# A change to a kernel

A Trainium2 kernel in Tile for eight cores. Each change is traced through the code before it is run; then its result is given, and at the end why.

## The inputs

From the reference program:

~~~python
kernel_name = 'mk_conv_preact_d2_conv_nchw64_r2_66e8d2'
~~~

The reference program's inputs, by name, type and shape, before any split over the cores:

~~~text
x: bfloat16 [16, 32, 64, 64]
L0_conv_w: bfloat16 [32, 32, 3, 3]
L0_conv_b: bfloat16 [32]
L0_conv_w_child: bfloat16 [32, 32, 3, 3]
L0_conv_b_child: bfloat16 [32]
L0_conv_gate: bfloat16 [1]
L1_conv_dictionary: bfloat16 [512, 256]
~~~

## The kernel

This version passes the check below. Parts that the changes do not touch are left out, as marked.

~~~python
import numpy as np
import concourse.tile as tile
from concourse import bass, mybir
from concourse.alu_op_type import AluOpType as A
from concourse.libnrt import PhysicalAddress, get_dma_mask_from_physical, logical_to_physical_core_id
ACT = mybir.ActivationFunctionType
F32 = mybir.dt.float32
BF = mybir.dt.bfloat16
FR = mybir.dt.float32r
X = mybir.AxisListType.X
KMAX = 5
DEPS = 1e-5
def input_shard_spec():
    return {"x": (("core_a", "core_b", "hbm"), None, None, None)}
def _phys(logical, node_id_4):
    return logical_to_physical_core_id(logical, node_id_4, trn_type="TRN2")
def _mask(src, dst):
    return get_dma_mask_from_physical(src, dst)
def _consts():
    p = np.arange(128)
    ident = np.eye(128, dtype=np.float32)
    mean4 = (p[:, None] % 32 == p[None, :] % 32).astype(np.float32) * 0.25
    m32 = (p[:, None] % 32 == np.arange(32)[None, :]).astype(np.float32)
    return np.ascontiguousarray(np.concatenate([ident, mean4, m32], axis=1))
class Plan:
    GAP = {"DD": 0.13, "PP": 0.0, "AA": 0.1, "GG": 0.1, "DP": 0.28, "AP": 0.18, "DA": 0.15, "AD": 0.16}
    WINDOW = 0.08
    def __init__(self):
        self.tasks, self.lead = {}, {}
    def add(self, name, engine, dur, deps, fn, lead=0.0):
        self.lead[name] = lead
        assert name not in self.tasks and all(d in self.tasks for d in deps), (name, deps)
        self.tasks[name] = (engine, dur, tuple(deps), fn)
    def gap(self, a, b):
        return self.GAP.get(a + b, 0.2)
    def emit(self, filler=None):
        names = list(self.tasks)
        tail = {}
        for nm_ in reversed(names):
            tail.setdefault(nm_, 0.0)
            engine, dur, deps, _ = self.tasks[nm_]
            for d in deps:
                de = self.tasks[d][0]
                step = tail[nm_] + (min(dur) if isinstance(dur, tuple) else dur) + self.gap(de[0], engine[0])
                tail[d] = max(tail.get(d, 0.0), step)
        free = {"D": 0.0, "P": 0.9, "A": 0.0, "G": 0.0}
        end, where, left = {}, {}, set(names)
        while left:
            options = []
            for nm_ in left:
                engine, dur, deps, _ = self.tasks[nm_]
                if any(d in left for d in deps):
                    continue
                durs = dur if isinstance(dur, tuple) else (dur,)
                best = None
                for e, du in zip(engine, durs):
                    start = max([free[e]] + [end[d] + self.gap(where[d], e) for d in deps])
                    if best is None or start + du < best[0] + best[2]:
                        best = (start, e, du)
                options.append((best, nm_))
            first = min(o[0][0] for o in options)
            near = [o for o in options if o[0][0] <= first + self.WINDOW]
            (start, e, du), nm_ = max(near, key=lambda o: (tail[o[1]] + self.lead[o[1]], o[1]))
            if e == "P" and filler:
                while start - free["P"] > 0.16 and filler(end, free["P"]):
                    free["P"] += 0.131
            self.tasks[nm_][3](e) if len(self.tasks[nm_][0]) > 1 else self.tasks[nm_][3]()
            free[e] = end[nm_] = start + du
            where[nm_] = e
            left.remove(nm_)
def kernel(tc: tile.TileContext, ins: dict, outs: list) -> None:
    nc = tc.nc
    V, S, P, T = nc.vector, nc.scalar, nc.gpsimd, nc.tensor
    x = ins["x"]
    out = outs[0]
    table = nc.inline_tensor(_consts())
    ties = nc.inline_tensor((1.0 - np.arange(256) * 2.0**-22).astype(np.float32)[None])
    from contextlib import ExitStack
    with ExitStack() as es:
        cst = es.enter_context(tc.sbuf_pool(name="cst", bufs=1))
        pp = es.enter_context(tc.psum_pool(name="pp", bufs=1))
        def bank(i, dtype=F32):
            return pp.tile([128, 512 if dtype == F32 else 1024], dtype, name=f"bank{i}", tag=f"bank{i}", bufs=1)
        Hb = {(0, t): bank(t) for t in range(2)}
        xr = [cst.tile([128, 16, 64], BF, name=f"xr{n}") for n in range(2)]
        w0 = cst.tile([128, 2, 288], BF, name="w0")
        bb = cst.tile([128, 2], BF, name="bb")
        gt = cst.tile([128, 1], BF, name="gt")
        ct = cst.tile([128, 288], F32, name="ct")
        dr = cst.tile([128, 4, 256], BF, name="dr")
        nm = [cst.tile([128, 2, 256], F32, name=f"nm{n}") for n in range(2)]
        def load_w(eng, i, nm_):
            eng.dma_start(out=w0[:, i, :], in_=ins[nm_][:].rearrange("o c a b -> o (c a b)")
                          .unsqueeze(0).to_broadcast([4, 32, 288]))
        def load_x(eng, n):
            src = x[n]
            eng.dma_start(out=xr[n][:].rearrange("p a b -> p (a b)"),
                          in_=bass.AP(src.tensor, src.offset, [[64, 4], [256, 512], [1, 64]]))
# ... lines 99 to 109 left out
        ident = ct[:, 0:128]
        mean4 = ct[:, 128:256]
        m32 = ct[:, 256:288]
        x1 = [cst.tile([128, 16, 64], F32, name=f"x1_{n}") for n in range(2)]
        z = [cst.tile([128, 2, 4, 4, 32], FR, name=f"z{n}") for n in range(2)]
        Dn = cst.tile([128, 4, 256], FR, name="Dn")
        DT = cst.tile([128, 2, 4, 4, 32], BF, name="DT")
        Ghi = cst.tile([128, 2, 256], BF, name="Ghi")
        Glo = cst.tile([128, 2, 256], BF, name="Glo")
        with ExitStack() as es2:
            st = es2.enter_context(tc.sbuf_pool(name="st", bufs=1))
            py = [[bank(2 + 2 * n + h)[:].rearrange("p (a b) -> p a b", a=8) for h in range(2)] for n in range(2)]
            wz = st.tile([128, 512], BF, name="wz")
            V.memset(wz[:], 0.0)
            epsb = cst.tile([128, 1], F32, name="epsb")
            V.memset(epsb[:], 1e-5)
            ones1 = cst.tile([128, 128], F32, name="ones1")
            V.memset(ones1[:], 1.0)
            dummy = st.tile([128, 1], F32, name="dummy")
            S.activation(dummy[:], epsb[:], ACT.Sigmoid)
            Wx = st.tile([128, 2, 3, 4, 32], FR, name="Wx")
            W = st.tile([128, 3, 4, 32], FR, name="W3")
            V.memset(W[:].bitcast(F32), 0.0)
            V.memset(Wx[:].bitcast(F32), 0.0)
            xn = [st.tile([128, 18, 68], FR, name=f"xn{n}") for n in range(2)]
# ... lines 135 to 140 left out
            def warm(count):
                for _ in range(count):
                    T.matmul(pw, wz[:, 0:128], wz[:], start=True, stop=True)
            bs = {k: st.tile([128, 2, 6], F32, name=f"bs{k}") for k in ("a0", "a1", "b0", "b1")}
            aff = {}
            def stats(k, h):
                n = int(k[1])
                src = xr[n][:, 8 * h:8 * h + 8, :] if k[0] == "a" else py[n][h]
                V.bn_stats(out=bs[k][:, h, :], in_=src.rearrange("p a b -> p (a b)"))
            def aggr(k):
                mv = st.tile([128, 2], F32, name="mv_" + k)
                V.bn_aggr(out=mv[:], in_=bs[k][:].rearrange("p a b -> p (a b)"))
                aff[k] = [mv]
            def second(k):
                mv = aff[k][0]
                V.scalar_tensor_tensor(out=mv[:, 1:2], in0=mv[:, 0:1], scalar=mv[:, 0:1], in1=mv[:, 1:2],
                                       op0=A.mult, op1=A.add)
            def gather4(k):
                pm = bank(2 if k == "b1" else 6)[:, 0:2]
                T.matmul(pm, mean4, aff[k][0][:], start=True, stop=True)
                aff[k].append(pm)
            def var_a(k):
                ms = st.tile([128, 2], F32, name="ms_" + k)
                V.tensor_copy(ms[:], aff[k][1])
                aff[k].append(ms)
            def var_b(k):
                ms = aff[k][2]
                nv = st.tile([128, 1], F32, name="nv_" + k)
                V.scalar_tensor_tensor(out=nv[:], in0=ms[:, 0:1], scalar=ms[:, 0:1], in1=ms[:, 1:2],
                                       op0=A.mult, op1=A.subtract)
                aff[k].append(nv)
            def var_c(k):
                ve = st.tile([128, 1], F32, name="ve_" + k)
                V.tensor_scalar(out=ve[:], in0=aff[k][3][:], scalar1=-1.0, scalar2=0.0, op0=A.mult, op1=A.max)
                S.activation(ve[:], ve[:], ACT.Sqrt, bias=epsb[:])
                aff[k].append(ve)
            def rstd(k):
                rs = st.tile([128, 1], F32, name="rs_" + k)
                V.reciprocal(out=rs[:], in_=aff[k][4][:])
                aff[k].append(rs)
            def shift(k):
                nb = st.tile([128, 1], F32, name="nb_" + k)
                V.scalar_tensor_tensor(out=nb[:], in0=aff[k][2][:, 0:1], scalar=-1.0, in1=aff[k][5][:],
                                       op0=A.mult, op1=A.mult)
                aff[k].append(nb)
            def norm_x(n, eng, lo, hi):
                rs, nb = aff[f"a{n}"][5:7]
                if eng is S:
                    S.activation(xn[n][:, lo + 1:hi + 1, 2:66], xr[n][:, lo:hi, :], ACT.Identity, bias=nb[:], scale=rs[:])
                else:
                    V.tensor_scalar(out=xn[n][:, lo + 1:hi + 1, 2:66], in0=xr[n][:, lo:hi, :], scalar1=rs[:],
                                    scalar2=nb[:], op0=A.mult, op1=A.add)
            def norm_z(n, h, t):
                rs, nb = aff[f"b{n}"][5:7]
                src = py[n][h].rearrange("p (g t a) (b j) -> p t g (a b) j", g=2, t=2, j=4)[:, t]
                dst = z[n][:, t, :, 2 * h:2 * h + 2].rearrange("p j g r -> p g r j")
                if h == 0:
                    S.activation(dst, src, ACT.Identity, bias=nb[:], scale=rs[:])
                else:
                    V.tensor_scalar(out=dst, in0=src, scalar1=rs[:], scalar2=nb[:], op0=A.mult, op1=A.add)
            def conv_x(n, h):
                T.matmul(py[n][h], identb[:], xr[n][:, 8 * h:8 * h + 8, :], start=True, stop=False)
            def conv_mats(n, h, which):
                for m in which:
                    if m < 3:
                        T.matmul(py[n][h], W[:, m].rearrange("p a b -> p (a b)"),
                                 xn[n][:, 8 * h + 1:8 * h + 9, 1 + m:65 + m], start=False, stop=False)
                    else:
                        i, dx = (m - 3) % 2, (m - 3) // 2
                        T.matmul(py[n][h], Wx[:, i, dx].rearrange("p a b -> p (a b)"),
                                 xn[n][:, 8 * h + 2 * i:8 * h + 8 + 2 * i, 1 + dx:65 + dx],
                                 start=False, stop=m == 8)
            def correlate(n, t):
                for j in range(4):
                    T.matmul(Hb[n, t][:, 0:256], z[n][:, t, j].rearrange("p g r -> p (g r)"),
                             Dn[:, j, :], start=j == 0, stop=j == 3, skip_group_check=True)
            beff = st.tile([128, 1], F32, name="beff")
            def evacuate(n, h):
                S.activation(x1[n][:, 8 * h:8 * h + 8, :], py[n][h], ACT.Identity, bias=beff[:])
            order = tc.manual_schedule(engines={
                mybir.EngineType.PE, mybir.EngineType.DVE, mybir.EngineType.Activation, mybir.EngineType.Pool})
            order.__enter__()
            wsum = st.tile([128, 2], F32, name="wsum")
            V.tensor_reduce(out=wsum[:, 0:1], in_=w0[:, 0, :], op=A.add, axis=X, apply_absolute_value=True)
            wab = st.tile([128, 288], BF, name="wab")
            S.activation(wab[:], w0[:, 1, :], ACT.Abs, accum_out=wsum[:, 1:2])
            sg = st.tile([128, 1], F32, name="sg")
            S.activation(sg[:], gt[:], ACT.Sigmoid)
            S.activation(dummy[:], epsb[:], ACT.Sqrt)
            onesr = st.tile([128, 2], FR, name="onesr")
            S.copy(onesr[:], ones1[:, 0:2])
            dsq = st.tile([128, 4, 256], FR, name="dsq")
            S.activation(dsq[:].rearrange("p a b -> p (a b)"), dr[:].rearrange("p a b -> p (a b)"), ACT.Square)
            identb = cst.tile([128, 128], BF, name="identb")
# ... lines 235 to 238 left out
            sc = st.tile([128, 2], F32, name="sc")
            hs = st.tile([128, 2], F32, name="hs")
            nhs = st.tile([128, 2], F32, name="nhs")
# ... lines 242 to 246 left out
            tn = [st.tile([128, 288], BF, name=f"tn{i}") for i in range(2)]
            tq = [st.tile([128, 288], BF, name=f"tq{i}") for i in range(2)]
            def below(i):
                V.tensor_scalar(out=tn[i][:], in0=w0[:, i, :], scalar1=nhs[:, i:i + 1], scalar2=None, op0=A.is_lt)
            def ternary(i):
                V.scalar_tensor_tensor(out=tq[i][:], in0=w0[:, i, :], scalar=hs[:, i:i + 1], in1=tn[i][:],
                                       op0=A.is_gt, op1=A.subtract)
            below(1)
            aggr("a0")
            sc2 = st.tile([128, 1], F32, name="sc2")
            V.tensor_tensor(out=sc2[:], in0=sc[:, 1:2], in1=sg[:], op=A.mult)
            below(0)
            second("a0")
            conv_x(0, 0)
            conv_x(0, 1)
            gather4("a0")
            ternary(1)
            wc = st.tile([128, 288], F32, name="wc")
            S.activation(wc[:], tq[1][:], ACT.Copy, scale=sc2[:])
            ternary(0)
            var_a("a0")
            var_b("a0")
            var_c("a0")
            we = st.tile([128, 3, 3, 32], F32, name="we")
            V.scalar_tensor_tensor(out=we[:].rearrange("p a b c -> p (a b) c").rearrange("p t c -> p c t"),
                                   in0=tq[0][:].rearrange("p (c t) -> p c t", t=9), scalar=sc[:, 0:1],
                                   in1=wc[:].rearrange("p (c t) -> p c t", t=9), op0=A.mult, op1=A.add)
            rstd("a0")
            wt = st.tile([128, 3, 3, 32], F32, name="wt")
            for dy in (1, 0, 2):
                V.transpose(wt[:, 2 - dy].rearrange("p a b -> p (a b)"), we[:, dy].rearrange("p a b -> p (a b)"))
            shift("a0")
            warm(3)
            pn = bank(6)[:, 0:4].rearrange("p (a b) -> p a b", a=2)
            for c in range(2):
                for j in range(4):
                    T.matmul(pn[:, c, :], dsq[:, j, 128 * c:128 * c + 128], onesr[:],
                             start=(c == 0 and j == 0), stop=j == 3, skip_group_check=True)
            pg = bank(7)[:].rearrange("p (a b) -> p a b", a=2)
            for c in range(2):
                for j in range(4):
                    T.matmul(pg[:, c, :], dr[:, j, 128 * c:128 * c + 128], dr[:, j, :],
                             start=(c == 0 and j == 0), stop=j == 3, skip_group_check=True)
            warm(1)
            for q, eng in ((1, P), (2, S), (3, V), (0, P)):
                sl = slice(32 * q, 32 * q + 32)
                lo, hi = max(q - 1, 0), min(q + 1, 3)
                (eng.copy if eng is S else eng.tensor_copy)(
                    W[sl, :, lo:hi + 1, :], wt[sl, lo + 1 - q:hi + 2 - q].rearrange("p y x c -> p x y c"))
            P.tensor_copy(Wx[96:128, 0, :, 0, :], wt[96:128, 2])
            P.tensor_copy(Wx[0:32, 1, :, 3, :], wt[0:32, 0])
            norm_x(0, V, 0, 5)
            norm_x(0, S, 5, 9)
            nrm = st.tile([128, 2], F32, name="nrm")
            S.activation(nrm[:], pn[:, :, 0], ACT.Sqrt)
            norm_x(0, V, 9, 13)
            norm_x(0, S, 13, 16)
            conv_mats(0, 0, range(4))
            stats("a1", 0)
            stats("a1", 1)
            V.tensor_scalar(out=nrm[:], in0=nrm[:], scalar1=1e-10, scalar2=None, op0=A.add)
            aggr("a1")
            inv = st.tile([128, 2], F32, name="inv")
            V.reciprocal(out=inv[:], in_=nrm[:])
            second("a1")
            di = [st.tile([128, 128], F32, name=f"di{c}") for c in range(2)]
            for c in range(2):
                V.tensor_scalar(out=di[c][:], in0=ident, scalar1=inv[:, c:c + 1], scalar2=None, op0=A.mult)
            gather4("a1")
            conv_mats(0, 0, range(4, 6))
            pi_ = bank(6)[:, 0:256].rearrange("p (a b) -> p a b", a=2)
            for c in range(2):
                T.matmul(pi_[:, c, :], ones1[:], di[c][:], start=True, stop=True)
            conv_mats(0, 0, range(6, 9))
            conv_mats(0, 1, range(9))
            var_a("a1")
            invb = st.tile([128, 256], F32, name="invb")
            S.copy(invb[:], pi_.rearrange("p a b -> p (a b)"))
            for j in range(4):
                P.tensor_tensor(out=Dn[:, j, :], in0=dr[:, j, :], in1=invb[:], op=A.mult)
            var_b("a1")
            var_c("a1")
            stats("b0", 0)
            rstd("a1")
            shift("a1")
            V.scalar_tensor_tensor(out=beff[:], in0=bb[:, 1:2], scalar=sg[:], in1=bb[:, 0:1], op0=A.mult, op1=A.add)
            evacuate(0, 0)
            norm_x(1, V, 0, 9)
            norm_x(1, S, 9, 16)
            evacuate(0, 1)
            conv_x(1, 0)
            conv_mats(1, 0, range(4))
            stats("b0", 1)
            aggr("b0")
            second("b0")
            Gf = st.tile([128, 2, 256], F32, name="Gf")
            eb = st.tile([128, 128], BF, name="eb")
            P.tensor_scalar(out=eb[:], in0=ident, scalar1=DEPS, scalar2=None, op0=A.mult)
            def gram(c):
                V.scalar_tensor_tensor(out=Gf[:, c, :], in0=pg[:, c, :], scalar=inv[:, c:c + 1], in1=invb[:],
                                       op0=A.mult, op1=A.mult)
            gram(0)
            gather4("b0")
            conv_mats(1, 0, range(4, 9))
            conv_x(1, 1)
            conv_mats(1, 1, range(1))
            var_a("b0")
            var_b("b0")
            var_c("b0")
            gram(1)
            rstd("b0")
            shift("b0")
            om = es2.enter_context(tc.sbuf_pool(name="om", bufs=1))
            sig = [[om.tile([128, 2, 256], BF, name=f"sig{n}{k}") for k in range(KMAX)] for n in range(2)]
            At = [[om.tile([128, 2, 2, 128], BF, name=f"At{n}{k}") for k in range(KMAX)] for n in range(2)]
            GA = [om.tile([128, 2, 2, 6, 128], BF, name=f"GA{n}") for n in range(2)]
            GR = [[om.tile([128, 2, 256], FR, name=f"GR{n}{k}") for k in range(KMAX - 1)] for n in range(2)]
            mx = [om.tile([128, 2, KMAX], F32, name=f"mx{n}") for n in range(2)]
            PX = [om.tile([128, 2, KMAX, KMAX], F32, name=f"PX{n}") for n in range(2)]
            dgs = [[[om.tile([128, 128], FR, name=f"dg{n}{t}{j}") for j in range(KMAX - 1)] for t in range(2)]
                   for n in range(2)]
            dgb = [[[om.tile([128, 128], BF, name=f"db{n}{t}{j}") for j in range(KMAX)] for t in range(2)]
                   for n in range(2)]
            cf = [om.tile([128, 2, 2, 128], BF, name=f"cf{n}") for n in range(2)]
            ob = [cst.tile([128, 4, 4, 64], BF, name=f"ob{n}") for n in range(2)]
            one, two = (7, 4), (6, 5)
            for n in range(2):
                P.memset(PX[n][:], -1.0)
                P.memset(PX[n][:, :, 0, :], 0.0)
            plan = Plan()
            add = plan.add
            def glo():
                P.tensor_tensor(out=Glo[:], in0=Gf[:], in1=Ghi[:], op=A.subtract)
                for c in range(2):
                    P.tensor_tensor(out=Glo[:, c, 128 * c:128 * c + 128], in0=Glo[:, c, 128 * c:128 * c + 128],
                                    in1=eb[:], op=A.add)
            def root(k):
                ve = st.tile([128, 1], F32, name="ve_" + k)
                V.tensor_scalar(out=ve[:], in0=aff[k][3][:], scalar1=-1.0, scalar2=0.0, op0=A.mult, op1=A.max)
                aff[k].append(ve)
            def open_h1(t):
                Hb[1, t] = bank(2 + t)
                correlate(1, t)
            for t in range(2):
                for h in range(2):
                    plan.add(f"z0{h}{t}", "AD"[h], 0.45, (), lambda h=h, t=t: norm_z(0, h, t), lead=20.0)
                plan.add(f"cor0{t}", "P", 0.53, (f"z00{t}", f"z01{t}"), lambda t=t: correlate(0, t), lead=20.0)
            add("ghi", "A", 0.52, (), lambda: S.copy(Ghi[:], Gf[:]))
            add("glo", "G", 2.0, ("ghi",), glo)
            add("conv11a", "P", 1.05, (), lambda: conv_mats(1, 1, range(1, 5)))
            add("conv11", "P", 1.05, ("conv11a",), lambda: conv_mats(1, 1, range(5, 9)))
            add("stat10", "D", 0.6, (), lambda: stats("b1", 0))
            add("stat11", "D", 0.6, ("conv11",), lambda: stats("b1", 1))
            add("aggr1", "D", 0.08, ("stat10", "stat11"), lambda: aggr("b1"))
            add("second1", "D", 0.13, ("aggr1",), lambda: second("b1"))
            add("mean1", "P", 0.1, ("second1",), lambda: gather4("b1"))
            add("vara1", "D", 0.07, ("mean1",), lambda: var_a("b1"))
            add("varb1", "D", 0.07, ("vara1",), lambda: var_b("b1"))
            add("varc1", "D", 0.07, ("varb1",), lambda: root("b1"))
            add("root1", "A", 0.19, ("varc1",), lambda: S.activation(aff["b1"][4][:], aff["b1"][4][:], ACT.Sqrt,
                                                                      bias=epsb[:]))
            add("rstd1", "D", 0.08, ("root1",), lambda: rstd("b1"))
            add("shift1", "D", 0.07, ("rstd1",), lambda: shift("b1"))
            for h in range(2):
                add(f"evac1{h}", "A", 0.57, ("conv11",) if h else (), lambda h=h: evacuate(1, h))
            for t in range(2):
                for h in range(2):
                    add(f"z1{h}{t}", "AD"[h], 0.45, ("shift1",), lambda h=h, t=t: norm_z(1, h, t))
                add(f"cor1{t}", "P", 0.53, (f"z10{t}", f"z11{t}", "vara1"), lambda t=t: open_h1(t))
            vals = {}
            def correlations_t(n):
                ph = bank(two[n])[:].rearrange("p (c f) -> p c f", c=2)
                for c in range(2):
                    for j in range(4):
                        T.matmul(ph[:, c], Dn[:, j, 128 * c:128 * c + 128],
                                 z[n][:, :, j].rearrange("p t g r -> p t (g r)"),
                                 start=(c == 0 and j == 0), stop=j == 3, skip_group_check=True)
                vals["ph", n] = ph.rearrange("p c (t f) -> p (c t) f", t=2)
            def correlations_hi(n):
                S.copy(GA[n][:, :, :, 0, :].rearrange("p c t f -> p (c t) f"), vals["ph", n])
            def correlations_lo(n):
                V.tensor_tensor(out=GA[n][:, :, :, 5, :].rearrange("p c t f -> p (c t) f"), in0=vals["ph", n],
                                in1=GA[n][:, :, :, 0, :].rearrange("p c t f -> p (c t) f"), op=A.subtract)
            absH = [om.tile([128, 2, 256], F32, name=f"absH{n}") for n in range(2)]
            scr = [om.tile([128, 2, 256], F32, name=f"scr{n}") for n in range(2)]
            def magnitude(n, k, t):
                S.activation(absH[n][:, t, :], Hb[n, t][:, 0:256], ACT.Abs)
            def largest(n, k, t):
                V.tensor_tensor_reduce(out=scr[n][:, t, :], in0=absH[n][:, t, :], in1=nm[n][:, t, :],
                                       op0=A.mult, op1=A.max, scale=1.0, scalar=1e-30,
                                       accum_out=mx[n][:, t, k:k + 1])
            def onehot(n, k, t):
                V.tensor_scalar(out=sig[n][k][:, t, :], in0=scr[n][:, t, :], scalar1=mx[n][:, t, k:k + 1],
                                scalar2=None, op0=A.is_equal)
            def exclude(n, k, t):
                P.tensor_tensor(out=nm[n][:, t, :], in0=nm[n][:, t, :], in1=sig[n][k][:, t, :], op=A.subtract)
            def turn(n, k, t):
                pt = bank((one, two)[t][n], BF)[:, 0:256].rearrange("p (c f) -> p c f", c=2)
                for c in range(2):
                    T.transpose(pt[:, c], sig[n][k][:, t, 128 * c:128 * c + 128], identb[:])
                vals["pt", n, t] = pt
            def turned(n, k, t):
                S.copy(At[n][k][:, :, t, :], vals["pt", n, t])
            def gather(n, k):
                m = k
                a = At[n][k]
                pdg = bank(one[n])[:, 0:64 * (1 + m)].rearrange("p (t j q) -> p t j q", t=2, j=1 + m)
                for t in range(2):
                    for lo in range(2):
                        for c in range(2):
                            for g in range(4):
                                sl = slice(32 * g, 32 * g + 32)
                                js = slice(5, 6) if lo else slice(0, 1 + m)
                                T.matmul(pdg[sl, t, 0:1] if lo else pdg[sl, t], a[:, c, t, sl],
                                         GA[n][:, c, t, js, sl],
# ... lines 462 to 464 left out
            def tmp(nm_, n, m, shape):
                return om.tile([128] + shape, F32, name=f"{nm_}{n}", tag=f"{nm_}{n}{m}")
            es_ = [[om.tile([128, 2, KMAX], F32, name=f"e{n}{i}") for i in range(2)] for n in range(2)]
            def mask(n, k):
                mk = vals["mk", n] = tmp("mk", n, k, [2 * (1 + k), 32])
                V.tensor_tensor(out=mk[:], in0=vals["pdg", n].rearrange("p t j q -> p (t j) q"),
                                in1=m32.unsqueeze(1).to_broadcast([128, 2 * (1 + k), 32]), op=A.mult)
            def pick(n, k):
                vals["e", n] = es_[n][k % 2]
                if k == 0:
                    V.tensor_reduce(out=es_[n][0][:, :, 0], in_=vals["mk", n][:], op=A.add, axis=X, negate=True)
                else:
                    r = vals["r", n] = tmp("r", n, k, [2, 1 + k])
                    V.tensor_reduce(out=r[:].rearrange("p t j -> p (t j)"), in_=vals["mk", n][:], op=A.add, axis=X)
            def products(n, k):
                g = vals["r", n][:, :, 1:]
                pr = vals["pr", n] = tmp("pr", n, k, [2, 1 + k, k])
                V.tensor_tensor(out=pr[:], in0=PX[n][:, :, 0:1 + k, 0:k],
                                in1=g.unsqueeze(2).to_broadcast([128, 2, 1 + k, k]), op=A.mult)
            def sums(n, k):
                br = vals["br", n] = tmp("br", n, k, [2, 1 + k])
                V.tensor_reduce(out=br[:], in_=vals["pr", n][:], op=A.add, axis=X)
            def weight(n, k):
                ww = vals["ww", n] = tmp("ww", n, 0, [2, 1])
                g, b = vals["r", n][:, :, 1:], vals["br", n][:, :, 1:]
                if k == 1:
                    V.scalar_tensor_tensor(out=ww[:], in0=g, scalar=-1.0, in1=b, op0=A.mult, op1=A.mult)
                else:
                    gb = tmp("gb", n, k, [2, k])
                    for t in range(2):
                        V.tensor_tensor_reduce(out=gb[:, t], in0=g[:, t], in1=b[:, t], op0=A.mult, op1=A.add,
                                               scale=-1.0, scalar=0.0, accum_out=ww[:, t])
            def residual(n, k):
                hk = vals["hk", n] = tmp("hk", n, 0, [2, 1])
                V.tensor_tensor(out=hk[:], in0=vals["r", n][:, :, 0:1], in1=vals["br", n][:, :, 0:1], op=A.add)
            def norm(n, k):
                nn = vals["nn", n] = tmp("nn", n, 0, [2, 1])
                V.tensor_scalar(out=nn[:], in0=vals["ww", n][:], scalar1=1.0 - DEPS, scalar2=1.0, op0=A.min,
                                op1=A.subtract)
            def newest(n, k):
                V.tensor_tensor(out=vals["e", n][:, :, k:k + 1], in0=vals["hk", n][:], in1=vals["rn", n][:],
                                op=A.mult)
            def others(n, k):
                e = vals["e", n]
                V.tensor_tensor(out=e[:, :, 0:k], in0=vals["br", n][:, :, 1:],
                                in1=e[:, :, k:k + 1].to_broadcast([128, 2, k]), op=A.mult)
            def invert(n, k):
                rn = vals["rn", n] = tmp("rn", n, 0, [2, 1])
                V.reciprocal(out=rn[:], in_=vals["nn", n][:])
# ... lines 514 to 528 left out
            def rows(n, k):
                pgr = vals["pgr", n] = bank(two[n])[:].rearrange("p (t f) -> p t f", t=2)
                for t in range(2):
                    for i, (gg, c2) in enumerate(((Ghi, 0), (Ghi, 1), (Glo, 0), (Glo, 1))):
                        T.matmul(pgr[:, t], At[n][k][:, c2, t, :], gg[:, c2, :], start=(t == 0 and i == 0),
                                 stop=i == 3, skip_group_check=True)
            def rows_out(n, k):
                S.copy(GR[n][k][:], vals["pgr", n])
            def columns(n, k):
                pga = vals["pga", n] = bank(two[n])[:].rearrange("p (c f) -> p c f", c=2)
                for c in range(2):
                    for c2 in range(2):
                        T.matmul(pga[:, c], Ghi[:, c2, 128 * c:128 * c + 128],
                                 At[n][k][:, c2].rearrange("p a b -> p (a b)"),
                                 start=(c == 0 and c2 == 0), stop=c2 == 1, skip_group_check=True)
            def columns_out(n, k):
                S.copy(GA[n][:, :, :, 1 + k, :].rearrange("p c t f -> p (c t) f"),
                       vals["pga", n].rearrange("p c (t f) -> p (c t) f", t=2))
            def diagonal(eng, dst, src, scale):
                if eng == "D":
                    V.tensor_scalar(out=dst, in0=src, scalar1=scale, scalar2=None, op0=A.mult)
                else:
                    S.activation(dst, src, ACT.Copy, scale=scale)
            def step_diag(eng, n, k, t, j):
                diagonal(eng, dgs[n][t][j][:], ident, vals["e", n][:, t, j:j + 1])
            def accumulate(n, k, t, j, last):
                T.matmul(Hb[n, t][:, 0:256], dgs[n][t][j][:], GR[n][j][:, t, :], start=False, stop=last,
                         skip_group_check=True)
            def final_x(n):
                xg = PX[n][:, :, 0, :]
                V.tensor_tensor(out=xg, in0=xg, in1=vals["e", n][:], op=A.add)
            def final_diag(eng, n, t, j):
                diagonal(eng, dgb[n][t][j][:], identb[:], PX[n][:, t, 0, j:j + 1])
            def coefficients(n, t):
                pc = vals["pc", n, t] = bank((two, one)[t][n])[:, 0:256].rearrange("p (c f) -> p c f", c=2)
                for j in range(KMAX):
                    for c in range(2):
                        T.matmul(pc[:, c, :], sig[n][j][:, t, 128 * c:128 * c + 128], dgb[n][t][j][:],
                                 start=(j == 0 and c == 0), stop=j == KMAX - 1, skip_group_check=True)
            def coefficients_out(n, t):
                S.copy(cf[n][:, :, t, :], vals["pc", n, t])
            def dictionary(c):
                pd = vals["pd", c] = bank((one, two)[c][0], BF)[:, 0:512]
                for j in range(4):
                    T.transpose(pd[:, 128 * j:128 * j + 128], dr[:, j, 128 * c:128 * c + 128], identb[:])
            def dictionary_out(c):
                S.activation(DT[:, c].rearrange("p a b c -> p (a b c)"), vals["pd", c], ACT.Copy, scale=inv[:, c:c + 1])
            on = [[om.tile([128, 4, 32, 4], BF, name=f"on{n}{t}") for t in range(2)] for n in range(2)]
            def reconstruct(n, t):
                po = vals["po", n, t] = bank((two, one)[t][n])[:].rearrange("p (j f) -> p j f", j=4)
                for j in range(4):
                    for c in range(2):
                        T.matmul(po[:, j], DT[:, c, j].rearrange("p a b -> p (a b)"), cf[n][:, c, t, :],
                                 start=(c == 0 and j == 0), stop=c == 1, skip_group_check=True)
            def combine(n, t):
                V.tensor_tensor(out=on[n][t][:],
                                in0=x1[n][:].rearrange("p (g t b) (w j) -> p t g (b w) j", g=4, t=2, j=4)[:, t],
                                in1=vals["po", n, t].rearrange("p j (g f) -> p g f j", g=4), op=A.subtract)
            def regroup(n, t):
                pr = vals["pq", n, t] = bank((two, one)[t][n])[:].rearrange("p (b q w) -> p b q w", b=2, q=4)
                for q in range(4):
                    for g in range(4):
                        T.matmul(pr[32 * g:32 * g + 32, :, q, :], identb[:, 32 * q:32 * q + 32],
                                 on[n][t][:, g].rearrange("p f j -> p (f j)"), start=q == 0, stop=True,
                                 tile_position=(0, 32 * g), skip_group_check=True)
            def store(eng, n, t, b):
                (V.tensor_copy if eng == "D" else S.copy)(ob[n][:, 2 * t + b], vals["pq", n, t][:, b])
            def both(pattern):
                return tuple(pattern + str(t) for t in range(2))
            for n in range(2):
                def add(name, *args, lead=(4.0, 0.0)[n]):
                    first = name[:2] in ("ab", "tt", "eq", "tr", "at", "dg", "ac", "up") and name[4] == "0"
                    plan.add(name, *args, lead=lead + 0.0 * first)
                free2 = () if n == 0 else ("evac11",)
                L = lambda f, *a: (lambda: f(*a))
                F = lambda f, *a: (lambda e: f(e, *a))
                zs = () if n == 0 else ("z100", "z101", "z110", "z111")
                add(f"ct{n}", "P", 1.1, free2 + zs if n else ("z000", "z001", "z010", "z011"), L(correlations_t, n))
                add(f"ch{n}", "A", 0.48, (f"ct{n}",), L(correlations_hi, n))
                add(f"cl{n}", "D", 0.6, (f"ch{n}",), L(correlations_lo, n))
                for k in range(KMAX):
                    u = f"{n}{k}"
                    v = f"{n}{k - 1}"
                    for t in range(2):
                        ready = (f"cor{n}{t}",) if k == 0 else (f"up{v}{t}",)
                        add(f"ab{u}{t}", "A", 0.264, ready + ((f"tt{v}{t}",) if k else ()), L(magnitude, n, k, t))
                        add(f"tt{u}{t}", "D", 0.343, (f"ab{u}{t}",) + ((f"ex{v}{t}",) if k else ()), L(largest, n, k, t))
                        add(f"eq{u}{t}", "D", 0.263, (f"tt{u}{t}",), L(onehot, n, k, t))
                        if k < KMAX - 1:
                            add(f"ex{u}{t}", "G", 0.58, (f"eq{u}{t}",), L(exclude, n, k, t))
                        prior = ()
                        if k == 0:
                            prior = (f"cl{n}",) if t else (("evac10",) if n else ())
                        elif t:
                            prior = (f"co{v}",)
                        else:
                            prior = (f"mk{v}",)
                        add(f"tr{u}{t}", "P", 0.15, (f"eq{u}{t}",) + prior, L(turn, n, k, t))
                        add(f"at{u}{t}", "A", 0.264, (f"tr{u}{t}",), L(turned, n, k, t))
                    add(f"ga{u}", "P", 0.45, both(f"at{u}") + (f"cl{n}",) + ((f"co{v}",) if k else ()), L(gather, n, k))
                    add(f"mk{u}", "D", 0.07 + 0.067 * (1 + k), (f"ga{u}",), L(mask, n, k))
                    pk = ((f"xt{v}",) + (both(f"up{v}"))) if k else ()
# ... lines 631 to 644 left out
                    add(f"xt{u}", "G", 1.2 if k else 0.15, solved + ((f"rn{u}",) if k else ()), L(extend, n, k))
                    add(f"ro{u}", "P", 1.1, both(f"at{u}") + ("glo",), L(rows, n, k))
                    add(f"rw{u}", "A", 0.48, (f"ro{u}",), L(rows_out, n, k))
                    add(f"ci{u}", "P", 0.55, (f"rw{u}",), L(columns, n, k))
                    add(f"co{u}", "A", 0.48, (f"ci{u}",), L(columns_out, n, k))
                    for t in range(2):
                        last = f"rw{u}"
                        order_j = [k] + list(range(k))
                        for i, j in enumerate(order_j):
                            fin = i == k
                            add(f"dg{u}{t}{j}", "DA", (0.196, 0.293), (f"en{u}" if j == k and k else solved[-1],)
                                + both(f"ab{u}"), F(step_diag, n, k, t, j))
                            add(f"up{u}{t}" if fin else f"ac{u}{t}{j}", "P", 0.13, (f"dg{u}{t}{j}", last),
# ... lines 658 to 676 left out
            def filler(end, now):
                for n in range(2):
                    for k in range(KMAX):
                        if end.get(f"ab{n}{k}0", 99e3) + 0.5 < now and f"dg{n}{k}0{k}" not in end:
                            T.matmul(Hb[n, 0][:, 256:512], wz[:, 0:128], wz[:, 0:256], start=False, stop=True,
                                     skip_group_check=True)
                            return True
                return False
            plan.emit(filler)
            order.__exit__(None, None, None)
        ev = [[cst.tile([128, 7, 512], BF, name=f"ev{n}{t}") for t in range(2)] for n in range(2)]
# ... lines 688 to 712 left out
~~~

## The check

Each version is built for the chip and then run in the instruction-level simulator with its race detector on. The run must end, and the outputs must be finite and agree with the reference within bounds. A version can fail by a data race, a semaphore race, a deadlock, NaN or inf, wrong values, a read of memory that it has not written, or a refusal by the build. The simulator fills memory that was never written with NaN and refuses most reads of bytes that still belong to an earlier tile. Tile gives a tile its slot at its first write; tiles of one tag take their slots in the order in which the code first writes them, while other ready work may be reordered; a deadlock over slots is found when the kernel is built. The race detector takes semaphore waits and drains, with what follows from them, as order. Queue order serves between TensorE's matmuls and transposes, except in the row-tile case below; on another engine it does not order a compute instruction's write after an earlier compute instruction's read, whatever the distance. It also counts as data races, when nothing orders them, two engines on one PSUM bank and 32-partition quadrant, reads included; two matmuls from different row tiles of one tiling mode into one bank and quadrant; and two Pool instructions in which different Q7 cores both read or both write the same 16 partitions, the cores being counted from each operand's start partition. A wait on an engine's compute instruction covers its earlier compute instructions. Most reads of SBUF or PSUM bytes last written under another tensor's name are refused, padding included.

## Change 1, to the kernel above

~~~diff
--- before.py
+++ after.py
@@ -43,7 +43,7 @@
                 de = self.tasks[d][0]
                 step = tail[nm_] + (min(dur) if isinstance(dur, tuple) else dur) + self.gap(de[0], engine[0])
                 tail[d] = max(tail.get(d, 0.0), step)
-        free = {"D": 0.0, "P": 0.9, "A": 0.0, "G": 0.0}
+        free = {"D": 0.2, "P": 1.2, "A": 0.35, "G": 2.1}
         end, where, left = {}, {}, set(names)
         while left:
             options = []
@@ -156,7 +156,7 @@
                 V.scalar_tensor_tensor(out=mv[:, 1:2], in0=mv[:, 0:1], scalar=mv[:, 0:1], in1=mv[:, 1:2],
                                        op0=A.mult, op1=A.add)
             def gather4(k):
-                pm = bank(2 if k == "b1" else 6)[:, 0:2]
+                pm = Hb[0, 1][:, 0:2] if k == "a1" else bank(2 if k == "b1" else 6)[:, 0:2]
                 T.matmul(pm, mean4, aff[k][0][:], start=True, stop=True)
                 aff[k].append(pm)
             def var_a(k):
@@ -295,67 +295,13 @@
                     W[sl, :, lo:hi + 1, :], wt[sl, lo + 1 - q:hi + 2 - q].rearrange("p y x c -> p x y c"))
             P.tensor_copy(Wx[96:128, 0, :, 0, :], wt[96:128, 2])
             P.tensor_copy(Wx[0:32, 1, :, 3, :], wt[0:32, 0])
-            norm_x(0, V, 0, 5)
-            norm_x(0, S, 5, 9)
             nrm = st.tile([128, 2], F32, name="nrm")
-            S.activation(nrm[:], pn[:, :, 0], ACT.Sqrt)
-            norm_x(0, V, 9, 13)
-            norm_x(0, S, 13, 16)
-            conv_mats(0, 0, range(4))
-            stats("a1", 0)
-            stats("a1", 1)
-            V.tensor_scalar(out=nrm[:], in0=nrm[:], scalar1=1e-10, scalar2=None, op0=A.add)
-            aggr("a1")
             inv = st.tile([128, 2], F32, name="inv")
-            V.reciprocal(out=inv[:], in_=nrm[:])
-            second("a1")
             di = [st.tile([128, 128], F32, name=f"di{c}") for c in range(2)]
-            for c in range(2):
-                V.tensor_scalar(out=di[c][:], in0=ident, scalar1=inv[:, c:c + 1], scalar2=None, op0=A.mult)
-            gather4("a1")
-            conv_mats(0, 0, range(4, 6))
-            pi_ = bank(6)[:, 0:256].rearrange("p (a b) -> p a b", a=2)
-            for c in range(2):
-                T.matmul(pi_[:, c, :], ones1[:], di[c][:], start=True, stop=True)
-            conv_mats(0, 0, range(6, 9))
-            conv_mats(0, 1, range(9))
-            var_a("a1")
             invb = st.tile([128, 256], F32, name="invb")
-            S.copy(invb[:], pi_.rearrange("p a b -> p (a b)"))
-            for j in range(4):
-                P.tensor_tensor(out=Dn[:, j, :], in0=dr[:, j, :], in1=invb[:], op=A.mult)
-            var_b("a1")
-            var_c("a1")
-            stats("b0", 0)
-            rstd("a1")
-            shift("a1")
-            V.scalar_tensor_tensor(out=beff[:], in0=bb[:, 1:2], scalar=sg[:], in1=bb[:, 0:1], op0=A.mult, op1=A.add)
-            evacuate(0, 0)
-            norm_x(1, V, 0, 9)
-            norm_x(1, S, 9, 16)
-            evacuate(0, 1)
-            conv_x(1, 0)
-            conv_mats(1, 0, range(4))
-            stats("b0", 1)
-            aggr("b0")
-            second("b0")
             Gf = st.tile([128, 2, 256], F32, name="Gf")
             eb = st.tile([128, 128], BF, name="eb")
             P.tensor_scalar(out=eb[:], in0=ident, scalar1=DEPS, scalar2=None, op0=A.mult)
-            def gram(c):
-                V.scalar_tensor_tensor(out=Gf[:, c, :], in0=pg[:, c, :], scalar=inv[:, c:c + 1], in1=invb[:],
-                                       op0=A.mult, op1=A.mult)
-            gram(0)
-            gather4("b0")
-            conv_mats(1, 0, range(4, 9))
-            conv_x(1, 1)
-            conv_mats(1, 1, range(1))
-            var_a("b0")
-            var_b("b0")
-            var_c("b0")
-            gram(1)
-            rstd("b0")
-            shift("b0")
             om = es2.enter_context(tc.sbuf_pool(name="om", bufs=1))
             sig = [[om.tile([128, 2, 256], BF, name=f"sig{n}{k}") for k in range(KMAX)] for n in range(2)]
             At = [[om.tile([128, 2, 2, 128], BF, name=f"At{n}{k}") for k in range(KMAX)] for n in range(2)]
@@ -387,32 +333,77 @@
             def open_h1(t):
                 Hb[1, t] = bank(2 + t)
                 correlate(1, t)
+            def gram(c):
+                V.scalar_tensor_tensor(out=Gf[:, c, :], in0=pg[:, c, :], scalar=inv[:, c:c + 1], in1=invb[:],
+                                       op0=A.mult, op1=A.mult)
+            def spread():
+                for c in range(2):
+                    V.tensor_scalar(out=di[c][:], in0=ident, scalar1=inv[:, c:c + 1], scalar2=None, op0=A.mult)
+            def norms():
+                for c in range(2):
+                    T.matmul(Hb[0, 0][:, 128 * c:128 * c + 128], ones1[:], di[c][:], start=c == 0, stop=True,
+                             skip_group_check=True)
+            def normed(eng, j):
+                (V if eng == "D" else P).tensor_tensor(out=Dn[:, j, :], in0=dr[:, j, :], in1=invb[:], op=A.mult)
+            def chain(k, deps, extra=()):
+                add("ag" + k, "D", 0.08, deps, lambda: aggr(k))
+                add("se" + k, "D", 0.13, ("ag" + k,), lambda: second(k))
+                add("me" + k, "P", 0.05, ("se" + k,) + extra, lambda: gather4(k))
+                add("va" + k, "D", 0.07, ("me" + k,), lambda: var_a(k))
+                add("vb" + k, "D", 0.13, ("va" + k,), lambda: var_b(k))
+                add("vc" + k, "D", 0.07, ("vb" + k,), lambda: root(k))
+                add("rt" + k, "A", 0.19, ("vc" + k,), lambda: S.activation(aff[k][4][:], aff[k][4][:], ACT.Sqrt,
+                                                                          bias=epsb[:]))
+                add("rs" + k, "D", 0.08, ("rt" + k,), lambda: rstd(k))
+                add("sh" + k, "D", 0.07, ("rs" + k,), lambda: shift(k))
+            def normalize(n, deps):
+                for i, (lo, hi, e, du) in enumerate(((0, 5, "D", 0.52), (5, 9, "A", 0.49), (9, 13, "D", 0.42),
+                                                     (13, 16, "A", 0.44))):
+                    add(f"nx{n}{i}", e, du, deps, lambda e=e, lo=lo, hi=hi: norm_x(n, V if e == "D" else S, lo, hi))
+            def convolve(n):
+                for h in range(2):
+                    if n:
+                        add(f"c{n}{h}x", "P", 0.26, (), lambda h=h: conv_x(n, h))
+                    need = (f"nx{n}0", f"nx{n}1") if h == 0 else (f"nx{n}1", f"nx{n}2", f"nx{n}3")
+                    for i, r in enumerate((range(3), range(3, 6), range(6, 9))):
+                        need = need + ((f"c{n}{h}x",) if n and i == 0 else ()) + ((f"c{n}{h}{i - 1}",) if i else ())
+                        add(f"c{n}{h}{i}", "P", 0.79, need, lambda h=h, r=r: conv_mats(n, h, r))
+                    add(f"sb{n}{h}", "D", 0.6, (f"c{n}{h}2",), lambda h=h: stats(f"b{n}", h))
+                    add(f"evac{n}{h}", "A", 0.57, (f"c{n}{h}2", "beff"), lambda h=h: evacuate(n, h))
+            add("beff", "D", 0.13, (), lambda: V.scalar_tensor_tensor(
+                out=beff[:], in0=bb[:, 1:2], scalar=sg[:], in1=bb[:, 0:1], op0=A.mult, op1=A.add))
+            normalize(0, ())
+            add("nrm", "A", 0.06, (), lambda: S.activation(nrm[:], pn[:, :, 0], ACT.Sqrt))
+            add("nrm2", "D", 0.07, ("nrm",), lambda: V.tensor_scalar(out=nrm[:], in0=nrm[:], scalar1=1e-10,
+                                                                    scalar2=None, op0=A.add))
+            add("inv", "D", 0.08, ("nrm2",), lambda: V.reciprocal(out=inv[:], in_=nrm[:]))
+            for h in range(2):
+                add(f"sa{h}", "D", 0.6, (), lambda h=h: stats("a1", h))
+            convolve(0)
+            chain("a1", ("sa0", "sa1"))
+            add("di", "D", 0.4, ("inv",), spread)
+            add("inb", "P", 0.27, ("di",), norms)
+            add("invb", "A", 0.264, ("inb",), lambda: S.copy(invb[:], Hb[0, 0][:, 0:256]))
+            for j in range(4):
+                add(f"dn{j}", "GD", (0.625, 0.3), ("invb",), lambda e, j=j: normed(e, j))
+            for c in range(2):
+                add(f"gr{c}", "D", 0.4, ("invb",), lambda c=c: gram(c))
+            add("ghi", "A", 0.52, ("gr0", "gr1"), lambda: S.copy(Ghi[:], Gf[:]))
+            add("glo", "G", 2.0, ("ghi",), glo)
+            normalize(1, ("sha1",))
+            convolve(1)
+            chain("b0", ("sb00", "sb01"), ("nrm",))
+            dn = tuple(f"dn{j}" for j in range(4))
             for t in range(2):
                 for h in range(2):
-                    plan.add(f"z0{h}{t}", "AD"[h], 0.45, (), lambda h=h, t=t: norm_z(0, h, t), lead=20.0)
-                plan.add(f"cor0{t}", "P", 0.53, (f"z00{t}", f"z01{t}"), lambda t=t: correlate(0, t), lead=20.0)
-            add("ghi", "A", 0.52, (), lambda: S.copy(Ghi[:], Gf[:]))
-            add("glo", "G", 2.0, ("ghi",), glo)
-            add("conv11a", "P", 1.05, (), lambda: conv_mats(1, 1, range(1, 5)))
-            add("conv11", "P", 1.05, ("conv11a",), lambda: conv_mats(1, 1, range(5, 9)))
-            add("stat10", "D", 0.6, (), lambda: stats("b1", 0))
-            add("stat11", "D", 0.6, ("conv11",), lambda: stats("b1", 1))
-            add("aggr1", "D", 0.08, ("stat10", "stat11"), lambda: aggr("b1"))
-            add("second1", "D", 0.13, ("aggr1",), lambda: second("b1"))
-            add("mean1", "P", 0.1, ("second1",), lambda: gather4("b1"))
-            add("vara1", "D", 0.07, ("mean1",), lambda: var_a("b1"))
-            add("varb1", "D", 0.07, ("vara1",), lambda: var_b("b1"))
-            add("varc1", "D", 0.07, ("varb1",), lambda: root("b1"))
-            add("root1", "A", 0.19, ("varc1",), lambda: S.activation(aff["b1"][4][:], aff["b1"][4][:], ACT.Sqrt,
-                                                                      bias=epsb[:]))
-            add("rstd1", "D", 0.08, ("root1",), lambda: rstd("b1"))
-            add("shift1", "D", 0.07, ("rstd1",), lambda: shift("b1"))
-            for h in range(2):
-                add(f"evac1{h}", "A", 0.57, ("conv11",) if h else (), lambda h=h: evacuate(1, h))
+                    add(f"z0{h}{t}", "AD"[h], 0.45, ("shb0",), lambda h=h, t=t: norm_z(0, h, t))
+                add(f"cor0{t}", "P", 0.53, (f"z00{t}", f"z01{t}", "invb", "vaa1") + dn, lambda t=t: correlate(0, t))
+            chain("b1", ("sb10", "sb11"), ("evac00",))
             for t in range(2):
                 for h in range(2):
-                    add(f"z1{h}{t}", "AD"[h], 0.45, ("shift1",), lambda h=h, t=t: norm_z(1, h, t))
-                add(f"cor1{t}", "P", 0.53, (f"z10{t}", f"z11{t}", "vara1"), lambda t=t: open_h1(t))
+                    add(f"z1{h}{t}", "AD"[h], 0.45, ("shb1",), lambda h=h, t=t: norm_z(1, h, t))
+                add(f"cor1{t}", "P", 0.53, (f"z10{t}", f"z11{t}", "vab1", "evac00", "evac01") + dn,
+                    lambda t=t: open_h1(t))
             vals = {}
             def correlations_t(n):
                 ph = bank(two[n])[:].rearrange("p (c f) -> p c f", c=2)
@@ -596,14 +587,14 @@
             def both(pattern):
                 return tuple(pattern + str(t) for t in range(2))
             for n in range(2):
-                def add(name, *args, lead=(4.0, 0.0)[n]):
+                def add(name, *args, lead=(5.0, 0.0)[n]):
                     first = name[:2] in ("ab", "tt", "eq", "tr", "at", "dg", "ac", "up") and name[4] == "0"
                     plan.add(name, *args, lead=lead + 0.0 * first)
                 free2 = () if n == 0 else ("evac11",)
                 L = lambda f, *a: (lambda: f(*a))
                 F = lambda f, *a: (lambda e: f(e, *a))
                 zs = () if n == 0 else ("z100", "z101", "z110", "z111")
-                add(f"ct{n}", "P", 1.1, free2 + zs if n else ("z000", "z001", "z010", "z011"), L(correlations_t, n))
+                add(f"ct{n}", "P", 1.1, free2 + zs if n else ("z000", "z001", "z010", "z011", "vab0"), L(correlations_t, n))
                 add(f"ch{n}", "A", 0.48, (f"ct{n}",), L(correlations_hi, n))
                 add(f"cl{n}", "D", 0.6, (f"ch{n}",), L(correlations_lo, n))
                 for k in range(KMAX):
@@ -618,7 +609,7 @@
                             add(f"ex{u}{t}", "G", 0.58, (f"eq{u}{t}",), L(exclude, n, k, t))
                         prior = ()
                         if k == 0:
-                            prior = (f"cl{n}",) if t else (("evac10",) if n else ())
+                            prior = (f"cl{n}",) if t else (("evac10",) if n else ("gr0", "gr1"))
                         elif t:
                             prior = (f"co{v}",)
                         else:
~~~

### Trace

1. Hunks in order.
 - `free` in `emit`: start times D 0.2, P 1.2, A 0.35, G 2.1.
 - `gather4`: for "a1" the output is `Hb[0, 1][:, 0:2]` (bank 1); "b0" keeps a fresh `bank(6)`, "b1" a fresh `bank(2)`.
 - The hand-ordered block (norms, convolutions of both images, a1 and b0 statistics, gram) is removed.
 - It returns as plan tasks: `normalize`, `convolve`, `chain`, `spread`, `norms` (into `Hb[0, 0]`, bank 0), `normed`, `gram`. The z0 tasks lose `lead=20.0`.
 - Lead of image 0's later tasks goes from 4.0 to 5.0; `ct0` gains "vab0"; `tr000` gains "gr0", "gr1".

2. `norms` uses `start=c == 0`. The first matmul clears the written-bits of bank 0, so the second, on columns 128:256, overwrites. `invb` reads 0:256, and `cor0{t}` lists "invb" and "vaa1" before `correlate` restarts banks 0 and 1. This closes.

3. Convolution rows: for h=0 the taps read xn rows 0..9. `nx00` writes 1..5 and `nx01` writes 6..9; row 0 is padding, whose fill is left out. For h=1, rows 8..16 come from nx01, nx02 and nx03; row 17 is padding. `c{n}{h}{i}` is chained on i, so the accumulation order holds. List indices in `aff[k]` (mv, pm, ms, nv, ve, rs, nb) match the order of `chain`. This closes.

4. Bank tags have one buffer. Bank 6: pn is read by "nrm", and `meb0` lists "nrm"; `ct0` lists "vab0". Bank 7: pg is read by gr0 and gr1, which `tr000` lists. Bank 5: `ct1` lists evac11 and all z1. These close.

5. Bank 2 is the remaining one. `py[0][0]` is its tile, with readers `sb00`, `evac00`, `z000`, `z001` (`norm_z` with h=0). The next tile of tag bank2 is written by `gather4("b1")`, task `meb1`, whose dependencies are `("seb1", "evac00")`. No edge leads from `z000` or `z001` to `meb1`. Question: does `emit` nevertheless place z00t first? Formerly z0 had lead 20 and b0's chain was emitted before the plan. Both supports are gone, so the list scheduler must be run by hand.

6. Tails, counted back to the start of `ro{n}0` (the same path in the printed lines for n=0 and 1): cor 2.43, ct 2.51, z on A 3.79, sh 4.47, rs 4.67, rt 4.91, vc 5.25, va 5.71, me 5.98, se 6.31, ag 6.57, sb 6.78, c··2 7.58, c··1 8.37, c··0 9.16, sa 13.19, inb 4.13. Leads of these new tasks are 0. The tails behind `ro` pass through lines left out; call image 0's excess over image 1 there d.

7. Early trips. D: sa1 0.2, sa0 0.8, nx02 1.4, aga1 1.82, nx00 1.90. P: c11x 1.2, c10x 1.46, c010 2.10, mea1 2.89, c000 2.94, c011 3.73, c001 4.52, c012 5.31 to 6.10. The a1 chain reaches sha1 at 4.65, and nx10..nx13 end by 5.80.

8. Middle trip at P = 6.10: ready are c110, c100 (9.16), c002 (7.58 + d), inb (4.13 + d). The largest wins, so c110 and c100 run to 7.68. With d = 0, c111 and c101 (8.37) follow to 9.26. Then c112, c102 and c002 tie at 7.58; the name breaks the tie, `max` takes the larger, giving c112, c102, c002, the last ending at 11.63. So image 1's convolution ends before c002.

9. With d = 0: sb11 and sb10 run on D from 10.25 and 11.04, agb1 near 11.8, seb1 close behind. `sb00` cannot start before 11.83 and takes 0.6. `evac00` ends about 12.4, so `meb1` starts near 12.6. `meb0` needs sb00, agb0 and seb0, so comes later still, about 13. On PE, `meb1` precedes `meb0`.

10. Consequence. `meb1` first-writes the new bank2 tile and must await release of `py[0][0]`, which includes z000 and z001. Those need shb0, which needs vab0, which needs `meb0`, queued behind `meb1` on the same TensorE queue under `manual_schedule`. That is a cycle.

11. Question: does a positive d rescue it? Take a modest d. c002 then precedes c112; it ends at 10.05, or at 8.47 if d exceeds 0.79, but c112 and c102 still outrank `meb0` (5.98 + d) while d is below 1.6. For c002 ending at 10.05: sb00 10.25, agb0 10.98, sb11 11.06 (seb0 is outside the window), seb0 11.66, sb10 11.83, meb0 12.07, vab0 12.43, agb1 12.56, vbb0 12.64, seb1 12.77, vcb0 12.90, meb1 about 13.18, rtb0 13.12 to 13.31. z000 waits for shb0, later than 13.47, so `meb1` is again emitted first.

12. On D, vab1 may start at 13.43 and rsb0 at 13.47, within `WINDOW`; vab1 has 5.71 against 4.67 + d, so it goes first for d below about 1.0. Then vab1 waits for `meb1`, `meb1` for z000, z000 for shb0, and shb0 sits behind vab1 on the Vector queue. The cycle closes on another engine. The Trainium skill's PSUM page says the ScalarE and VectorE queues are strict FIFO, so nothing passes vab1. A larger d might escape.

13. Other suspicion: `ct0` does not list the dn tasks and has lead 5.0, while `correlations_t` reads `Dn`. In the modest-d order, inb runs at about 11.6 and the dn tasks come near 12.6 to 14, while z0 ends after 14, so Dn is written first, narrowly. In the d = 0 order the cycle comes earlier.

14. `z101` reads bank 4, and `tr100` lists only evac10. z101 is ready no later than ab100 on A and has the larger tail, so it is emitted first. This closes.

15. Weighing: the missing z00t-before-`meb1` edge is the fault met first, and it yields a slot cycle in both orders traced; the Dn ordering is only a possible one. The tails behind `ro` are left out and could shift ties, which leaves some doubt. The forecast is a deadlock over the bank2 slot, found at build.

Verdict before the run: it deadlocks (chance of passing: 17 in 100).

### Result

The version deadlocked.

~~~text
concourse.bass_interp.DeadlockException: Deadlock detected!
Tile bank2_448 (needed by I-449, InstMatmult from kernel.py::160) is waiting for a slot of tag 'bank2' (without tag= or offset=, a tile's tag is its name) of pool 'pp' (bufs=1); all of that tag's slots are held by bank2_135.
If the tiles on a line above must be live at the same time, raise bufs= for their tag or give some of them another tag.
Core 0, ins I-451, InstMatmult from kernel.py::160 deadlocked waiting for instruction I-449, InstMatmult from kernel.py::160 to start in instruction I-451
Core 0, ins I-454, InstTensorCopy from kernel.py::164 deadlocked waiting for instruction I-449, InstMatmult from kernel.py::160 to complete in instruction I-454
Core 0, ins I-456, InstTensorCopy from kernel.py::164 deadlocked waiting for instruction I-451, InstMatmult from kernel.py::160 to complete in instruction I-456
Core 0, ins I-456, InstTensorCopy from kernel.py::164 deadlocked waiting for instruction I-454, InstTensorCopy from kernel.py::164 to start in instruction I-456
Core 0, ins I-458, InstTensorScalarPtr from kernel.py::169 deadlocked waiting for instruction I-454, InstTensorCopy from kernel.py::164 to complete in instruction I-458
Core 0, ins I-458, InstTensorScalarPtr from kernel.py::169 deadlocked waiting for instruction I-456, InstTensorCopy from kernel.py::164 to start in instruction I-458
Core 0, ins I-461, InstTensorScalarPtr from kernel.py::169 deadlocked waiting for instruction I-458, InstTensorScalarPtr from kernel.py::169 to start in instruction I-461
Core 0, ins I-463, InstTensorScalarPtr from kernel.py::331 deadlocked waiting for instruction I-458, InstTensorScalarPtr from kernel.py::169 to complete in instruction I-463
Core 0, ins I-463, InstTensorScalarPtr from kernel.py::331 dead
~~~

## Trying a fix

Steps 5 and 9 to 12 found this: I-449 is `meb1`, bank2_135 is `py[0][0]`, I-451 is `meb0`, I-454 `vab1`. The message is cut. `meb1` needs `z000`, `z001`. The same slip: `cor11` lacks `z010`, `z011`; `tr100` lacks `z101`; `ct0`, `ct1` lack `dn`.

~~~diff
--- before.py
+++ after.py
@@ -399,9 +399,9 @@
                     add(f"z0{h}{t}", "AD"[h], 0.45, ("shb0",), lambda h=h, t=t: norm_z(0, h, t))
                 add(f"cor0{t}", "P", 0.53, (f"z00{t}", f"z01{t}", "invb", "vaa1") + dn, lambda t=t: correlate(0, t))
-            chain("b1", ("sb10", "sb11"), ("evac00",))
+            chain("b1", ("sb10", "sb11"), ("evac00", "z000", "z001"))
             for t in range(2):
                 for h in range(2):
                     add(f"z1{h}{t}", "AD"[h], 0.45, ("shb1",), lambda h=h, t=t: norm_z(1, h, t))
-                add(f"cor1{t}", "P", 0.53, (f"z10{t}", f"z11{t}", "vab1", "evac00", "evac01") + dn,
+                add(f"cor1{t}", "P", 0.53, (f"z10{t}", f"z11{t}", "vab1", "evac00", "evac01", "z010", "z011") + dn,
                     lambda t=t: open_h1(t))
             vals = {}
@@ -595,5 +595,5 @@
                 F = lambda f, *a: (lambda e: f(e, *a))
                 zs = () if n == 0 else ("z100", "z101", "z110", "z111")
-                add(f"ct{n}", "P", 1.1, free2 + zs if n else ("z000", "z001", "z010", "z011", "vab0"), L(correlations_t, n))
+                add(f"ct{n}", "P", 1.1, dn + (free2 + zs if n else ("z000", "z001", "z010", "z011", "vab0")), L(correlations_t, n))
                 add(f"ch{n}", "A", 0.48, (f"ct{n}",), L(correlations_hi, n))
                 add(f"cl{n}", "D", 0.6, (f"ch{n}",), L(correlations_lo, n))
@@ -610,5 +610,5 @@
                         prior = ()
                         if k == 0:
-                            prior = (f"cl{n}",) if t else (("evac10",) if n else ("gr0", "gr1"))
+                            prior = (f"cl{n}",) if t else (("evac10", "z101") if n else ("gr0", "gr1"))
                         elif t:
                             prior = (f"co{v}",)
~~~

Every printed reader of `py[0][0]` is now emitted before `meb1`, so the bank2 slot can be released without an instruction queued behind it. The added edges point only to tasks already in the plan and make no cycle. Banks 3 and 4 and the writes of `Dn` get the same order. What stays open is the left-out tasks, whose dependencies may have relied on the old hand order, for instance for `x1` before `combine`; that is a moderate risk. Chance of passing: 82 in 100.

The patched version passed the check.

The run confirms that the four changed lines together order the slots for the check; none was tested alone, and the patched version was not run on a chip. "Steps 5 and 9 to 12 found this" is too wide: in steps 11 and 12 `meb0` is emitted before `meb1`, which the message contradicts. The patch cures the fault and keeps the change; `emit` loses only freedom, such as placing `ct0` before the `dn` tasks. The forecast's worry about left-out tasks was a guess.

## Why change 1 failed

The rule comes from the build's message and the code: a tile of a `bufs=1` tag waits until the previous tile's last use, read or write, is done, and under `manual_schedule` the queue of each engine it lists keeps its emitted order. So no reader of the old tile may depend on work queued behind the new tile's first write.

In the earlier kernel b0's chain was emitted before the plan, and the z0 tasks had no dependencies and a lead of 20. That put the readers of `py[0][0]` first.

On a chip. The build stops while the instructions are being ordered, so no program exists and nothing reaches a chip.

The trace in hindsight. Steps 5, 9 and 10 decided it, with the right cause: the missing edge, then `meb1` before `meb0`.

Step 5, "Bank 2 is the remaining one", is false: `open_h1(1)` takes `bank(3)` over `py[0][1]`, and `cor11` did not list `z010` and `z011`.

Step 9, "agb1 near 11.8, seb1 close behind", is false for its own d = 0: agb1 could start at 11.77, but sb00, possible at 11.83, lies within `WINDOW` and has the larger tail, 6.78 against 6.57. So sb00 runs first, to 12.43, agb1 follows, and seb1 starts near 12.64. `meb1` then starts near 13.05, not "near 12.6"; `meb0` follows near 13.18, so the order stands.

Step 11's agb0 at 10.98, ahead of sb11, holds only for d above 0.21: below that sb11, possible at 11.04, is within `WINDOW` and has the larger tail. `meb0` still comes before `meb1` there.

The result bears on the left-out excess d: `meb0` waits behind `meb1`, so the order of steps 11 and 12 did not occur. Step 13's narrow `Dn` order stays untested: the patched version adds `dn` to the dependencies of `ct0` and `ct1`, so it no longer rests on that order.

To carry over. When hand-ordered work becomes list-scheduled tasks over single-buffer PSUM tags, check that no reader of the old tile depends on work queued behind the task that first writes the new one. A safe way is to make that task depend on every such reader, directly or through other tasks: `meb1` now reaches `sb00` through `z000`, without listing it.
